# A change to a kernel

A Trainium2 kernel in raw Bass. Each change is traced through the code before it is run; then its result is given, and at the end why.

## The inputs

From the reference program:

~~~python
kernel_name = 'mk_seq_postln_d2_jaxref_r8_158de6'
~~~

The reference program's inputs, by name, type and shape:

~~~text
L0_attn_x: float32 [2, 1024, 128]
L0_attn_W_attn: float32 [128, 384]
L0_attn_b_attn: float32 [384]
L0_attn_W_proj: float32 [128, 128]
L0_attn_b_proj: float32 [128]
L0_attn_score_gain: float32 []
L0_ffn_gate_w: float32 [16, 128]
L0_ffn_Wg: float32 [16, 512, 128]
L0_ffn_Wu: float32 [16, 512, 128]
L0_ffn_Wd: float32 [16, 128, 512]
L0_ffn_Sg: float32 [256, 128]
L0_ffn_Su: float32 [256, 128]
L0_ffn_Sd: float32 [128, 256]
L1_attn_W_dq: float32 [128, 32]
L1_attn_W_uq: float32 [32, 128]
L1_attn_W_dkv: float32 [128, 32]
L1_attn_W_uk: float32 [32, 128]
L1_attn_W_uv: float32 [32, 128]
L1_attn_W_o: float32 [128, 128]
L1_ffn_Wg: float32 [128, 8]
L1_ffn_W1: float32 [8, 128, 256]
L1_ffn_W3: float32 [8, 128, 256]
L1_ffn_W2: float32 [8, 256, 128]
~~~

## The kernel

This version passes the check below. Parts that the changes do not touch are left out, as marked.

~~~python
from contextlib import ExitStack
import concourse.bass as bass
from concourse import mybir
F32 = mybir.dt.float32
BF16 = mybir.dt.bfloat16
F16 = mybir.dt.float16
I32 = mybir.dt.int32
U32 = mybir.dt.uint32
ALU = mybir.AluOpType
ACT = mybir.ActivationFunctionType
AX = mybir.AxisListType
P = 128
B = 2
T = 1024
NT = B * T // P
KT = T // P
H = 16
D = P // H
HQ = 4
NQ = B * H // HQ
BANK = 512
REP = 3
ROWS = REP * REP * D
VW = 32
EPS_LN = 1e-5
STEPS = [(0,)] + [(kt, KT - kt) for kt in range(1, KT // 2)] + [(KT // 2,)]
NS = len(STEPS)
def pieces(s):
    out, at = [], 0
    for kt in STEPS[s]:
        out.append((kt, at, T - kt * P))
        at += T - kt * P
    return out, at
def cut(lo, hi, edges):
    out, at = [], lo
    while at < hi:
        nxt = min(hi, ((at - edges) // BANK + 1) * BANK + edges)
        out.append((at, nxt))
        at = nxt
    return out
def score_cuts(s):
    return [(kt, a, b, kt * P + a - at) for kt, at, n in pieces(s)[0] for a, b in cut(at, at + n, 0)]
def value_cuts(s):
    return [(kt, at + qa - kt * P, qa, qb) for kt, at, n in pieces(s)[0] for qa, qb in cut(kt * P, T, 0)]
def spread(main, extra):
    out, done = [], 0
    for n, item in enumerate(main):
        out.append(item)
        upto = len(extra) * (n + 1) // len(main)
        out += extra[done:upto]
        done = upto
    return out + extra[done:]
def tail_groups():
    out = []
    for i in range(KT - 1):
        w = T - (i + 1) * P
        per, stride = (1, T) if w > BANK else (2, BANK) if w > BANK // 2 else (HQ, w)
        out += [(i, h0, per, stride) for h0 in range(0, HQ, per)]
    return out
TAIL = tail_groups()
# ... lines 61 to 65 left out
STEP_AT = [[job[0] for job in JOBS].index(s) for s in range(NS)] + [NJ]
# ... lines 67 to 74 left out
EVAC_AT = RELU_AT[1, ACT_HEAD]
# ... lines 76 to 78 left out
E0 = 16
I0 = 4 * P
CAP = 2 * B * T // E0
NH = CAP // P
# ... lines 83 to 89 left out
MROWS = ROWS + REP
# ... lines 91 to 93 left out
STACK_DMAS = 1 + REP
# ... lines 95 to 113 left out
def build(nc, a, out):
    with ExitStack() as whole:
        def sem(name):
            return whole.enter_context(nc.semaphore(name))
        def dram(name, shape, dt):
            return nc.dram_tensor(name, shape, dt, kind="Internal").ap()
        def sb(name, shape, dt, scope=whole):
            return scope.enter_context(nc.sbuf_tensor(name, shape, dt))
        q_parts = dram("q_parts", [NQ, D, REP, HQ, T], BF16)
        k_parts = dram("k_parts", [NQ, D, REP, HQ, T], BF16)
        xs_rows = dram("xs_rows", [B * T, XW], F32)
        moe_rows = [dram(f"moe_rows{i}", [B * T, P], F32) for i in range(2)]
        m_rows = dram("m_rows", [NQ, REP, HQ * T], BF16)
        causal_ps = [whole.enter_context(nc.psum_tensor(f"causal_ps{i}", [P, T], F32)) for i in range(2)]
        tail_ps = whole.enter_context(nc.psum_tensor("tail_ps", [P, T], F32))
        acc_ps = whole.enter_context(nc.psum_tensor("acc_ps", [P, T], F32))
        slots = [*causal_ps, tail_ps]
        banks = [t[:, h * BANK:(h + 1) * BANK] for t in (causal_ps[0], causal_ps[1], tail_ps, acc_ps)
# ... lines 132 to 134 left out
        Y = sb("Y", [P, KT, B * P], F32)
# ... lines 136 to 140 left out
        eps_ln = sb("eps_ln", [P, 1], F32)
# ... lines 142 to 146 left out
        pt = sb("pt", [P, 2, REP, T], BF16)
# ... lines 148 to 172 left out
        raised = sb("raised", [P, KT, HQ, D + 2], F32, A)
# ... lines 174 to 186 left out
        raw_sb = sem("raw_sb")
        part_out = [[sem(f"part_out{m}{n}") for n in range(REP)] for m in range(2)]
        v_full = sem("v_full")
        v_sb = sem("v_sb")
# ... lines 191 to 218 left out
        M = ExitStack()
# ... lines 220 to 225 left out
        S = sb("S", [P, NT, E0], F32, M)
# ... lines 227 to 245 left out
        slot = sb("slot", [P, NT * E0], I32, M)
# ... lines 247 to 261 left out
        idx = sb("idx", [P, E0, NH], I32, M)
        G = sb("G", [P, 4, NH, XW], F32, M)
        w_tok = sb("w_tok", [P, 4, NH], F32, M)
# ... lines 265 to 270 left out
        out_e = sb("out_e", [P, 4, NH, P], F32, M)
        M.close()
        N = ExitStack()
        latent = sb("latent", [2 * DC, B * T], F32, N)
        QM = sb("QM", [P, 2, HQ, T], BF16, N)
        KM = sb("KM", [P, 2, HQ, T], BF16, N)
        QE = sb("QE", [P, 2, HQ, T], BF16, N)
        KE = sb("KE", [P, 2, HQ, T], BF16, N)
        EX = sb("EX", [P, 2, HQ, T], F32, N)
        Esb = sb("Esb", [P, T], F32, N)
        projE = EX[:, :, :, :].rearrange("p a h t -> p (a h t)").rearrange("p (m t) -> p m t", t=T)
        mx = sb("mx", [P, 2, HQ, 12], F32, N)
        mxt = sb("mxt", [P, HQ, KT], F32, N)
        mparts = sb("mparts", [HQ * KT, REP, P], BF16, N)
# ... lines 285 to 347 left out
        weights = [sem(f"weights{k}") for k in range(4)]
        g_turned = sem("g_turned")
        g_sb = sem("g_sb")
        up_full = sem("up_full")
        gelu_done = sem("gelu_done")
        hid_done = sem("hid_done")
        down_full = sem("down_full")
        out_sb = sem("out_sb")
        scattered = [sem(f"scattered{i}") for i in range(2)]
        zeros_set = sem("zeros_set")
        zeros_out = sem("zeros_out")
        z_summed = sem("z_summed")
        z_in = [sem(f"z_in{n}") for n in range(CH)]
        w2_in = sem("w2_in")
        lat_full = sem("lat_full")
        lat_sb = sem("lat_sb")
# ... lines 364 to 369 stand in the diff
        mx_full = sem("mx_full")
        m_sb = sem("m_sb")
        m_chain = sem("m_chain")
        m_out = sem("m_out")
        exp_full = sem("exp_full")
        exp_done = sem("exp_done")
        exp_masked = sem("exp_masked")
        exp_summed = sem("exp_summed")
        e_out = sem("e_out")
        e_turned = sem("e_turned")
        e_normed = sem("e_normed")
        e_chain = sem("e_chain")
        f_gate_in = sem("f_gate_in")
        f_logits = sem("f_logits")
        f_max = sem("f_max")
        f_exp = sem("f_exp")
# ... lines 386 to 409 left out
        def _(sp):
            sp.dma_start(w_attn[:, 0:2 * P], a["w_qk"]).then_inc(w_qk_in, 16)
            sp.dma_start(XT[:, 0:T], a["xT"][:, 0:T]).then_inc(xT_in[0], 16)
            sp.dma_start(b_cols[:, :], a["b_cols"]).then_inc(cols_in, 16)
            sp.dma_start(gain[:, :], a["gain"].broadcast_to([P, 1])).then_inc(cols_in, 16)
            sp.dma_start(w_attn[:, 2 * P:3 * P], a["w_v"]).then_inc(wv_in, 16)
            sp.dma_start(b_v[:, :], a["b_attn"][2 * P:3 * P].unsqueeze(0).broadcast_to([P, P])).then_inc(wv_in, 16)
            sp.dma_start(XT[:, T:2 * T], a["xT"][:, T:2 * T]).then_inc(xT_in[1], 16)
            sp.dma_start(w_proj[:, :], a["w_proj"]).then_inc(w_in, 16)
            sp.dma_start(YT[:, 0, 0:P], a["b_proj"].unsqueeze(0).broadcast_to([P, P])).then_inc(w_in, 16)
            sp.dma_start(X[:, :, :], a["x"].rearrange("(i p) c -> p i c", p=P)).then_inc(x_in, 16)
            def store_parts(layer, b):
                for n in range(REP):
                    for m, parts in enumerate((q_parts, k_parts)):
                        sp.wait_ge(part_done, 2 * REP * (B * layer + b) + 2 * n + m + 1)
                        quads = slice(b * (NQ // B), (b + 1) * (NQ // B))
                        sp.dma_start(parts[quads, :, n].rearrange("k d h t -> (k d) h t"), pt[:, m, n, :]
                                     ).then_inc(part_out[m][n], 16)
            def parts_stored(layer, b):
# ... lines 429 to 444 stand in the diff
                load_stack(QS[:, par, :, :], KS[:, par, :, :], g, stack_in[par])
            for b in range(B):
                store_parts(0, b)
                parts_stored(0, b)
                load_quad(b, b)
            for j in range(NQ // 2 - 1):
                sp.wait_ge(step_summed, (2 * j + 1) * NS)
                load_quad(2 * j + 2, 0)
                sp.wait_ge(step_summed, (2 * j + 2) * NS)
                load_quad(2 * j + 3, 1)
            sp.wait_ge(zeros_set, 1)
            sp.dma_start(moe_rows[1].rearrange("(i p) d -> p i d", p=P), Z[:, :, :]).then_inc(zeros_out, 16)
            sp.wait_ge(normed, NQ)
            for dst, src in ((gate_t[:, :], a["gate_t"]), (sg_t[:, :], a["sg_t"]), (su_t[:, :], a["su_t"]),
                             (sd_t[:, :, :], a["sd_t"].rearrange("(k p) d -> p k d", p=P))):
                sp.dma_start(dst, src).then_inc(moe_w_in, 16)
# ... lines 461 to 465 left out
            def one_of(ap, e):
                return ap[e] if isinstance(e, int) else ap[bass.ds(e, 1), :, :].rearrange("o a b -> (o a) b")
# ... lines 468 to 482 left out
                for k in range(4):
                    sp.wait_ge(down_full, 4 * j + k + 1)
                    load_expert(4 * j + 4 + k, k)
            for i in range(2):
                sp.wait_ge(scattered[i], 16 * NH * E0 // 2)
            for n in range(CH):
                for z, rows in zip((Z, Z_odd), moe_rows):
                    sp.dma_start(z[:, n * CT:(n + 1) * CT, :],
                                 rows[n * BANK:(n + 1) * BANK, :].rearrange("(i p) d -> p i d", p=P)).then_inc(z_in[n], 16)
            def load_max(g, par):
                load_stack(QM[:, par, :, :], KM[:, par, :, :], g, max_in[par])
            def store_max(g):
                sp.wait_ge(m_sb, g + 1)
                sp.dma_start(one_of_rows(m_rows, g).rearrange("r (h t) -> h r t", t=P), mparts[:, :, :]).then_inc(m_out, 16)
            def load_exp(g, par):
                sp.wait_ge(m_out, 16 * (g + 1))
# ... lines 499 to 507 stand in the diff
            for par in range(2):
                sp.wait_ge(first_full, len(MAX) * (par + 1))
                load_max(2 + par, par)
                store_max(par)
                load_exp(par, par)
            parts_stored(1, 1)
            for j in range(NQ // 2 - 2):
                for par in range(2):
                    sp.wait_ge(max_full, len(MAX) * (2 * j + 1 + par))
                    load_max(2 * j + 4 + par, par)
                    store_max(2 * j + 2 + par)
                    sp.wait_ge(exp_summed, NS * (2 * j + 1 + par))
                    load_exp(2 * j + 2 + par, par)
            for par in range(2):
                store_max(NQ - 2 + par)
                sp.wait_ge(exp_summed, NS * (NQ - 3 + par))
                load_exp(NQ - 2 + par, par)
            sp.wait_ge(max_full, len(MAX) * (NQ - 2))
# ... lines 526 to 541 left out
        def _(pe):
            pe.wait_ge(w_qk_in, 16)
            for m in range(2 * B):
# ... lines 545 to 548 left out
                for n in range(T // BANK):
                    mm = pe.matmul(causal_ps[m % 2][:, n * BANK:(n + 1) * BANK],
# ... lines 551 to 553 left out
                if m % 2:
                    at_least(pe, v_sb, b)
                    pe.wait_ge(wv_in, 16 * 2)
                    for i in range(KT):
                        mm = pe.matmul(tail_ps[:, i * P:(i + 1) * P], XT[:, b * T + i * P:b * T + (i + 1) * P],
                                       w_attn[:, 2 * P:3 * P], start=True, stop=True)
                    mm.then_inc(v_full, 1)
            for b in range(B):
                pe.wait_ge(corr_ready, b + 1)
                for i in range(KT - 1):
                    mm = pe.matmul(acc_ps[:, b * BANK + i * H:b * BANK + (i + 1) * H],
# ... lines 565 to 567 left out
            pe.wait_ge(rest_done, 2 * REP * (B - 1) + 2)
            pe.wait_ge(v_sb, B)
# ... lines 570 to 576 left out
            def causal(slot, par, s, hh):
                for kt, c0, c1, q0 in score_cuts(s):
                    mm = pe.matmul(slot[:, c0:c1], KS[0:ROWS, par, hh, kt * P:(kt + 1) * P],
                                   QS[0:ROWS, par, hh, q0:q0 + c1 - c0], start=True, stop=True)
                return mm
            def tail(slot, par, s, n):
                i, h0, per, stride = TAIL[n]
                w = T - (i + 1) * P
                for hh in range(h0, h0 + per):
                    at = (hh - h0) * stride
                    for c0, c1 in cut(0, w, 0):
                        mm = pe.matmul(slot[:, at + c0:at + c1], QS[0:ROWS, par, hh, i * P:(i + 1) * P],
                                       KS[0:ROWS, par, hh, (i + 1) * P + c0:(i + 1) * P + c1], start=True, stop=True)
                return mm
            def sums(g, par, s, powered):
                rp, cuts = (par + s) % 2, value_cuts(s)
                def group(k):
                    kt, c0, qa, qb = cuts[k]
# ... lines 595 to 606 left out
                    for hh in range(HQ):
                        src, w = (R4, VS[:, par, kt, hh * VW:(hh + 1) * VW]) if powered else (R1, sum_sel[:, :])
                        last = powered and kt == STEPS[-2 if qb <= BANK else -1][0]
                        mm = pe.matmul(acc_ps[hh * VW:(hh + 1) * VW, qa:qb], w,
                                       src[:, rp, hh, c0:c0 + qb - qa],
                                       start=(kt == 0 and not powered), stop=last, tile_position=(0, hh * VW))
# ... lines 613 to 615 left out
            def turn(g, last=False):
                pe.wait_ge(acc_out, 2 * (g + 1))
                job_drained(pe, g + 1, PREV[TURN_AT + HELD] if not last else -1)
                for i in range(KT):
                    mm = pe.transpose(tail_ps[:, i * P:(i + 1) * P], Ysb[:, i * P:(i + 1) * P], ident[:, :])
                mm.then_inc(turned, 1)
            def quad(g, k, par, first=False):
                pe.wait_ge(stack_in[par], 16 * STACK_DMAS * (k + 1))
                for s in range(NS):
# ... lines 625 to 635 left out
                    at = EVAC_AT - STEP_AT[s] + 2 if s == 1 else 4
                    for job in jobs[:2] + spread(jobs[2:4], early) + jobs[4:at] + spread(jobs[max(at, 4):], late):
# ... lines 638 to 647 left out
            def hold(n, bank):
                for _ in range(n):
                    pe.matmul(banks[bank], pt[:, 0, 0, 0:P], pt[:, 1, 0, 0:BANK], start=True, stop=True)
            def turn_y(layer, n, bank):
# ... lines 652 to 654 left out
                for i in range(CT):
                    t = n * CT + i
                    mm = pe.transpose(banks[bank][:, i * P:(i + 1) * P],
                                      Y[:, t % KT, t // KT * P:(t // KT + 1) * P],
# ... lines 659 to 673 left out
            def turn_x(layer, use):
                for n in range(CH + 1):
                    if n < CH:
                        hold(6, 4 + n)
# ... lines 678 to 684 left out
            def route(n, gate, experts, done, bank=0, first=0):
                for i in range(n * CT, (n + 1) * CT):
                    at = (i - first) * experts
                    mm = pe.matmul(banks[bank][:, at:at + experts], XT[:, i * P:(i + 1) * P], gate[:, :],
                                   start=True, stop=True)
                mm.then_inc(done, 1)
# ... lines 691 to 693 left out
            hold(8, 1)
# ... lines 695 to 702 left out
            with pe.Fori(0, CH) as n:
                for k in range(IS // P):
                    total(3 * n + k)
                    for w, o in ((sg_t, 1), (su_t, 2)):
                        mm = pe.matmul(banks[o + 2 * k], w[:, k * P:(k + 1) * P], XT[:, bass.ds(n * BANK, BANK)],
# ... lines 708 to 716 left out
            with pe.Fori(3 * CH, ROUNDS) as r:
                total(r)
                hold(7, 6)
            pe.wait_ge(found, 1)
            pe.transpose(banks[1][:, 0:P], thr[:, 0:1].bitcast(F32).broadcast_to([P, P]), ident[:, :]
                         ).then_inc(thr_full, 1)
            hold(5, 6)
            pe.wait_ge(marked, 2)
            for c, flag in ((0, above), (1, equal)):
                pe.matmul(banks[2][:, c * 2 * P:(c + 1) * 2 * P], before_t[:, :],
                          flag[:, :, :].rearrange("p i e -> p (i e)"), start=True, stop=False, skip_group_check=True)
                for h in range(2):
# ... lines 729 to 733 left out
                    for n, (cnt, w) in enumerate(more):
                        mm = pe.matmul(banks[2][:, c * 2 * P + h * P:c * 2 * P + (h + 1) * P],
                                       cnt.broadcast_to([P, P]), w[:, :], start=False,
                                       stop=(h == 1 and n == len(more) - 1), skip_group_check=True)
            mm.then_inc(ranked, 1)
            hold(9, 6)
# ... lines 740 to 748 left out
            for q in range(2):
                for h in range(NH):
                    mm = pe.matmul(banks[5][:, (q * NH + h) * 8:(q * NH + h + 1) * 8],
# ... lines 752 to 754 left out
            hold(16, 6)
            pe.wait_ge(idx_sb, 1)
            def turn_tokens(j, k):
                pe.wait_ge(gathered[k], 16 * NH * (j + 1))
# ... lines 759 to 762 left out
                for h in range(NH):
# ... lines 764 to 777 left out
            def expert_down(j, k):
                pe.wait_ge(hid_done, 16 * j + 4 * k + 4)
                if k >= 2 or not isinstance(j, int) or j > 0:
                    pe.wait_ge(out_sb, 4 * j + k - 1)
                for h in range(NH):
# ... lines 783 to 809 left out
                              start=True, stop=True).then_inc(lat_full, 1)
                pe.wait_ge(lat_sb, (b + 1) * CH // B)
            def turn_rows(b):
                for n in range(b * CH // B, (b + 1) * CH // B):
                    pe.wait_ge(ln_x, CH + n + 1)
                    for i in range(CT):
                        mm = pe.transpose(banks[4 + n][:, i * P:(i + 1) * P], X[:, n * CT + i, :], ident[:, :])
                    mm.then_inc(xt_full, 1)
            def queries_or_keys(b, m, dst):
                r0 = DC * m
                for n in range(T // BANK):
                    mm = pe.matmul(dst[:, n * BANK:(n + 1) * BANK], w_up[r0:r0 + DC, 0, :],
                                   latent[r0:r0 + DC, b * T + n * BANK:b * T + (n + 1) * BANK], start=True, stop=True)
                mm.then_inc(proj_full, 1)
            def values(b, dst):
                for i in range(KT):
# ... lines 826 to 831 stand in the diff
                queries_or_keys(0, m, causal_ps[m])
# ... lines 833 to 850 stand in the diff
                    at += w
                return mm
            def max_job(g, par, n):
                at_least(pe, max_done, len(MAX) * (g - 2) + n - 1)
                if n < 2:
                    at_least(pe, m_sb, g)
                    at_least(pe, e_normed, g - 2)
                row_scores(tail_ps[:, n % 2 * BANK:(n % 2 + 1) * BANK], par, n).then_inc(max_full, 1)
            def first_job(g, i):
                i += len(MAX) * g
# ... lines 861 to 866 stand in the diff
                pe.transpose(slot[0:HQ * KT, 0:P], mxt[:, :, :], ident[:, :]).then_inc(mx_full, 1)
            def exp_scores(g, par, s, hh):
                cuts = score_cuts(s)
                def one(n):
# ... lines 871 to 878 stand in the diff
            def exp_sums(g, par, s):
                rp, cuts = (par + s) % 2, value_cuts(s)
                def group(k):
                    kt, c0, qa, qb = cuts[k]
                    if k == 0:
                        pe.wait_ge(exp_masked, HQ * NS * g + HQ * (s + 1))
                        if s == 0:
                            at_least(pe, e_out, g)
                            pe.wait_ge(v_ready, NQ + g + 1)
                    for hh in range(HQ):
                        mm = pe.matmul(acc_ps[hh * VW:(hh + 1) * VW, qa:qb], VS[:, par, kt, hh * VW:(hh + 1) * VW],
                                       EX[:, rp, hh, c0:c0 + qb - qa], start=(kt == 0),
                                       stop=(kt == STEPS[-2 if qb <= BANK else -1][0]), tile_position=(0, hh * VW))
                    if k == len(cuts) - 1:
                        mm.then_inc(exp_summed, 1)
                return [(2 * (qb - qa), lambda k=k: group(k)) for k, (_, _, qa, qb) in enumerate(cuts)]
            def turn_exp(g):
                pe.wait_ge(e_out, g + 1)
                for i in range(KT):
                    mm = pe.transpose(tail_ps[:, i * P:(i + 1) * P], Esb[:, i * P:(i + 1) * P], ident[:, :])
                mm.then_inc(e_turned, 1)
            def run_all(jobs):
                for _, job in jobs:
                    job()
            def among(jobs, extra):
                out, done, passed, total = [], 0, 0, sum(w for w, _ in jobs)
                for w, job in jobs:
                    while done < len(extra) and passed + w / 2 >= total * (done + 0.5) / len(extra):
                        out.append(extra[done])
                        done += 1
                    out.append((w, job))
                    passed += w
                return out + extra[done:]
            def max_part(g, par, s):
# ... lines 913 to 924 stand in the diff
                if part == 0:
                    at_least(pe, e_normed, NQ - 2)
                    if n:
                        pe.wait_ge(yt_sb, CH + n)
                    turn_y(1, n, 4)
                else:
                    if n:
                        pe.wait_ge(z_sb, CH + n)
                    times_w(1, n, 5)
            def exp_quad(g, k, par, with_max, first=False, turn_maxima=True, beside=None):
                pe.wait_ge(exp_in[par], 16 * (STACK_DMAS + 1) * (k + 1))
                if with_max:
                    pe.wait_ge(max_in[par], 16 * STACK_DMAS * (k + 2))
                for hh in range(2):
                    run_all(exp_scores(g, par, 0, hh))
                if first:
                    turn_max(1, acc_ps)
# ... lines 942 to 1041 left out
        def _(act):
            def rests(layer, b, n, m):
                return 2 * REP * b + 2 * n + m + 1 if layer == 0 else 2 * REP * B + 2 * (REP - 1) * b + 2 * (n - 1) + m + 1
            def cut_parts(layer, b, values, rest_of):
                for n in range(REP):
                    for m in range(2):
# ... lines 1048 to 1052 left out
                        src = (causal_ps[m][:, :] if layer and n == 0 else
                               (rest_of if n else values)[:, 2 * b + m, :])
                        act.activation(pt[:, m, n, :], src, ACT.Copy).then_inc(part_done, 1)
# ... lines 1056 to 1063 left out
            def square(g, par, s, h0):
                rp, width = (par + s) % 2, pieces(s)[1]
                if h0 == 0:
# ... lines 1067 to 1071 left out
                act.activation(R4[:, rp, h0:h0 + 2, 0:width], R1[:, rp, h0:h0 + 2, 0:width], ACT.Square
                               ).then_inc(squared, 1)
            def fourth(g, par, s, h0):
                rp, (_, _, n) = (par + s) % 2, pieces(s)[0][0]
                act.wait_ge(squared, 2 * (NS * g + s) + h0 // 2 + 1)
                act.activation(R4[:, rp, h0:h0 + 2, P:n], R4[:, rp, h0:h0 + 2, P:n], ACT.Square
                               ).then_inc(fourth_act, 1)
            def evacuate(g, half):
# ... lines 1080 to 1083 left out
                act.activation(Ysb[:, cols], acc_ps[:, cols], ACT.Copy).then_inc(acc_out, 1)
# ... lines 1085 to 1099 left out
            act.wait_ge(part_done, 2 * REP * B)
# ... lines 1101 to 1106 left out
            for h0 in (0, 2):
                square(NQ - 1, 1, NS - 1, h0)
            for h0 in (0, 2):
                fourth(NQ - 1, 1, NS - 1, h0)
            evacuate(NQ - 1, 0)
            evacuate(NQ - 1, 1)
            def copy_yt(layer, n, bank):
                act.wait_ge(yt_full, CH * layer + n + 1)
                at_least(act, out_full, CH * layer + n - 1 if n > 1 else 0)
                act.activation(YT[:, n % 2, :], banks[bank], ACT.Copy).then_inc(yt_sb, 1)
            def deviation(layer, n):
                act.wait_ge(ln_var, CH * layer + n + 1)
                act.activation(spread_sb[:, 0, n * CT:(n + 1) * CT], mean_var[:, n * CT:(n + 1) * CT, 1], ACT.Sqrt,
                               bias=eps_ln[:, 0:1]).then_inc(ln_std, 1)
            def copy_xt(layer, n):
                act.wait_ge(xt_full, CH * layer + n + 1)
                bank = XT2_BANK[n] if layer == 2 else 4 + n
                act.activation(XT[:, n * BANK:(n + 1) * BANK], banks[bank], ACT.Copy).then_inc(xt_sb, 1)
# ... lines 1125 to 1139 left out
            act.wait_ge(masks_ready, 4)
            for i in range(NT):
                if i % (NT // 2) == 0:
                    act.wait_ge(hot_hi_ready, i // (NT // 2) + 1)
                act.activation(hot_hi[:, i, :], hot_hi[:, i, :], ACT.Copy, scale=token[:, i:i + 1]).then_inc(token_hot, 1)
            def gelu_expert(j, k):
                for m in range(I0 // P):
                    act.wait_ge(up_full, 16 * j + 4 * k + m + 1)
                    if k > 0 or not isinstance(j, int) or j > 0:
                        act.wait_ge(hid_done, 16 * j + 4 * k + m - 3)
                    act.activation(act_e[:, m, :], banks[2 + m][:, 0:CAP], ACT.Gelu).then_inc(gelu_done, 1)
            for k in range(4):
                gelu_expert(0, k)
            with act.Fori(1, E0 // 4) as j:
                for k in range(4):
                    gelu_expert(j, k)
# ... lines 1156 to 1161 stand in the diff
            copy_xt(1, 1)
            deviation(1, 2)
            copy_latent(0)
            copy_latent(1)
            deviation(1, 3)
            cut_parts(1, 0, projE, projE)
            copy_xt(1, 2)
            copy_xt(1, 3)
            copy_latent(2)
# ... lines 1171 to 1179 stand in the diff
                        act.wait_ge(rest_done, rests(1, 1, n, m))
                    else:
                        act.wait_ge(raw_sb, m + 1)
                    act.wait_ge(part_out[m][n], 16 * (B + 1))
                    act.activation(pt[:, m, n, :], projE[:, 2 + m, :], ACT.Copy).then_inc(part_done, 1)
                    act.wait_ge(part_done, 2 * REP * (B + 1) + 2 * n + m + 1)
                    act.dma_start(parts[NQ // B:NQ, :, n].rearrange("k d h t -> (k d) h t"), pt[:, m, n, :]
                                  ).then_inc(part_out[m][n], 16)
            def exps_of(g, par, s, hh):
                rp, width = (par + s) % 2, pieces(s)[1]
                act.wait_ge(exp_full, HQ * NS * g + HQ * s + hh + 1)
                if hh == 0:
                    at_least(act, exp_summed, NS * g + s - 1)
                act.activation(EX[:, rp, hh, 0:width], causal_ps[hh % 2][:, 0:width], ACT.Exp,
                               scale=float(D) ** -0.5).then_inc(exp_done, 1)
            def exp_evacuate(g):
                act.wait_ge(exp_summed, NS * (g + 1))
                at_least(act, e_turned, g)
                act.activation(Esb[:, :], acc_ps[:, :], ACT.Copy).then_inc(e_out, 1)
# ... lines 1199 to 1253 left out
        def _(dve):
# ... lines 1255 to 1259 left out
            dve.memset(eps_ln[:, :], EPS_LN)
# ... lines 1261 to 1265 left out
            dve.memset(sum_sel[:, D + 1:D + 2], 1.0)
# ... lines 1267 to 1270 left out
            def take_rests(layer, b, rests, values=None):
                for n in range(REP - 1):
                    for m in range(2):
                        rest = rests[:, 2 * b + m, :]
                        dve.wait_ge(part_done, 2 * REP * (B * layer + b) + 2 * n + m + 1)
                        src = (values[m][:, :] if layer else values[:, 2 * b + m, :]) if n == 0 else rest
                        dve.tensor_tensor(rest, src, pt[:, m, n, :],
                                          ALU.subtract).then_inc(rest_done, 1)
            for b in range(B):
                q, k = proj[:, 2 * b, :], proj[:, 2 * b + 1, :]
                dve.wait_ge(proj_full, 2 * b + 1)
                dve.tensor_scalar(q, causal_ps[0][:, :], b_cols[:, 0:1], gain_sign[:, :],
                                  ALU.add, ALU.mult).then_inc(rest_done, 1)
                dve.wait_ge(proj_full, 2 * b + 2)
                link(dve.tensor_scalar(k, causal_ps[1][:, :], b_cols[:, 1:2], 0.0, ALU.add, ALU.add,
# ... lines 1286 to 1291 left out
                dve.tensor_tensor(Y[:, :, b * P:(b + 1) * P], tail_ps[:, :].rearrange("p (i c) -> p i c", c=P),
                                  b_v[:, :].unsqueeze(1).broadcast_to([P, KT, P]), ALU.add).then_inc(v_sb, 1)
                dve.tensor_reduce(k_tiles[:, b, :], k.rearrange("p (i t) -> p i t", t=P), AX.X, ALU.add
                                  ).then_inc(key_sums, 1)
            def take_corr():
                dve.wait_ge(corr_full, B)
                for b in range(B):
                    ins = dve.tensor_copy(corr[:, b * (NQ // B):(b + 1) * (NQ // B), 0:KT - 1, :],
                                          acc_ps[:, b * BANK:b * BANK + (KT - 1) * H].rearrange(
                                              "p (i k h) -> p k i h", i=KT - 1, h=HQ))
                ins.then_inc(corr_full, 1)
            def keep(par, s, hh, slot):
                rp, width = (par + s) % 2, pieces(s)[1]
                return dve.tensor_scalar(R1[:, rp, hh, 0:width], slot[:, 0:width], 0.0, None, ALU.max)
            def add_up(par, n, slot):
                i, h0, per, stride = TAIL[n]
                w = T - (i + 1) * P
                return dve.tensor_reduce(tails[:, par, i, h0:h0 + per],
                                         slot[:, 0:per * stride].rearrange("p (h w) -> p h w", w=stride)[:, :, 0:w],
# ... lines 1311 to 1321 left out
            def y_of(g):
                heads = slice(HQ * D * g, HQ * D * (g + 1)) if isinstance(g, int) else bass.ds(g * (HQ * D), HQ * D)
                return Y[:, :, heads].rearrange("p i (h d) -> p i h d", d=D)
            def corr_of(g):
                if isinstance(g, int):
                    return corr[:, g, :, :]
                return corr[:, bass.ds(g, 1), :, :].rearrange("p o i h -> p (o i) h")
            def lift(g):
                got = tail_ps[:, :].rearrange("p (i h w) -> p i h w", i=KT, w=VW)
                dve.wait_ge(turned, g + 1)
                at_least(dve, normed, g)
                dve.tensor_copy(raised[:, :, :, :], got[:, :, :, 0:D + 2]).then_inc(lifted, 1)
            def normalise(g, par, n):
# ... lines 1335 to 1340 left out
                if n == 1:
                    ins = dve.scalar_tensor_tensor(sums, raised[:, :, :, D + 1], 2.0, sums, ALU.mult, ALU.add)
# ... lines 1343 to 1350 left out
                elif n == 6:
                    ins = dve.scalar_tensor_tensor(den, z4, 1e-6, raised[:, :, :, D], ALU.mult, ALU.add)
                elif n == 7:
                    ins = dve.reciprocal(w, den)
                else:
                    dve.tensor_tensor(y_of(g), raised[:, :, :, 0:D],
                                      w.unsqueeze(3).broadcast_to([P, KT, HQ, D]), ALU.mult).then_inc(normed, 1)
# ... lines 1358 to 1411 left out
            dve.tensor_tensor(S[:, :, :], got, row1[:, :].unsqueeze(2).broadcast_to([P, NT, E0]),
# ... lines 1413 to 1416 left out
            dve.tensor_tensor(S[:, :, :], S[:, :, :], row3[:, :].unsqueeze(2).broadcast_to([P, NT, E0]),
# ... lines 1418 to 1425 left out
            def search_round(r, between=None):
# ... lines 1427 to 1439 left out
                dve.tensor_tensor(cand[:, :], two_bits[:, :], thr[:, 0:1].broadcast_to([P, 4]),
# ... lines 1441 to 1445 left out
            def shared_out(n):
                dve.wait_ge(sh_down, n + 1)
                dve.tensor_tensor(Z[:, bass.ds(n * CT, CT), :], X[:, bass.ds(n * CT, CT), :],
# ... lines 1449 to 1463 left out
            for flag, op in ((above, ALU.is_gt), (equal, ALU.is_equal)):
                dve.tensor_tensor(flag[:, :, :], S[:, :, :], thr_t[:, :].unsqueeze(1).broadcast_to([P, NT, E0]), op
# ... lines 1466 to 1473 left out
            link(dve.scalar_tensor_tensor(slot[:, :], rank_a[:, :], big, rank_b[:, :], ALU.add, ALU.add))
            dve.tensor_scalar(slot_hi[:, :], slot[:, :], 4, None, ALU.logical_shift_right)
            link(dve.tensor_scalar(slot_lo[:, :], slot[:, :], 15, None, ALU.bitwise_and))
# ... lines 1477 to 1480 left out
            for h in range(2):
                for hot_x, digit, ready in ((hot_hi, hi_f, hot_hi_ready), (hot_lo, lo_f, hot_lo_ready)):
                    dve.tensor_tensor(hot_x[:, :, :].rearrange("p i (e s) -> p (i e) s", s=16)[:, h * half:(h + 1) * half, :],
                                      digit[:, h * half:(h + 1) * half].unsqueeze(2).broadcast_to([P, half, 16]),
                                      iota16[:, :].unsqueeze(1).broadcast_to([P, half, 16]), ALU.is_equal
                                      ).then_inc(ready, 1)
            dve.wait_ge(listed, 1)
            for q in range(2):
# ... lines 1489 to 1491 left out
                for h in range(NH):
                    ins = dve.tensor_tensor(turned_l[:, q, h, :, :], own_hi[:, :, :],
                                            lists[:, q, h * 8:(h + 1) * 8].unsqueeze(1).broadcast_to([P, 16, 8]),
# ... lines 1495 to 1497 left out
            dve.tensor_copy(idx[:, :, :].rearrange("p (q e) h -> p q h e", q=2),
                            banks[5][:, 0:2 * NH * 8].rearrange("p (q h e) -> p q h e", q=2, e=8)).then_inc(idx_sb, 1)
            def take_tokens(j, k):
# ... lines 1501 to 1504 left out
                w_col = G[:, k, :, col:col + 1] if isinstance(j, int) else G[:, k, :, bass.ds(col, 1)]
                dve.tensor_copy(w_tok[:, k, :].unsqueeze(2), w_col)
# ... lines 1507 to 1514 left out
            def weigh(j, k):
                dve.wait_ge(down_full, 4 * j + k + 1)
                if not isinstance(j, int) or j > 0:
                    dve.wait_ge(scattered[k % 2], 16 * NH * (2 * j + k // 2 - 1))
                for h in range(NH):
                    ins = dve.tensor_scalar(out_e[:, k, h, :], banks[6 + k % 2][:, h * P:(h + 1) * P],
                                            w_tok[:, k, h:h + 1], None, ALU.mult)
                ins.then_inc(out_sb, 1)
# ... lines 1523 to 1552 left out
            take_rests(1, 0, projE, causal_ps)
            dve.wait_ge(v_full, B + 1)
            dve.tensor_copy(Y[:, :, 0:P], tail_ps[:, :].rearrange("p (i c) -> p i c", c=P)).then_inc(v_sb, 1)
            def row_max_of(g, par, n):
                half = n % 2
                dve.wait_ge(max_full, len(MAX) * (g - 2) + n + 1)
                maxima(par, n, tail_ps[:, half * BANK:(half + 1) * BANK], dve.tensor_reduce, ALU.max, negate=True
                       ).then_inc(max_done, 1)
            def parts_of_max(g, par):
# ... lines 1562 to 1572 left out
                src = (acc_ps if isinstance(g, int) and g < 2 else tail_ps)[0:HQ * KT, 0:P]
# ... lines 1574 to 1581 left out
            def exp_normalise(g):
                got = tail_ps[:, :].rearrange("p (i h w) -> p i h w", i=KT, w=VW)
                d3 = den[:, :].rearrange("p (i h) -> p i h", h=HQ)
                dve.wait_ge(e_turned, g + 1)
                dve.reciprocal(d3, got[:, :, :, D]).then_inc(e_chain, 1)
                dve.wait_ge(e_chain, g + 1)
                dve.tensor_tensor(y_of(g), got[:, :, :, 0:D],
                                  d3.unsqueeze(3).broadcast_to([P, KT, HQ, D]), ALU.mult).then_inc(e_normed, 1)
# ... lines 1590 to 1621 left out
            def gate_logits(b, bank):
# ... lines 1623 to 1626 left out
                dve.tensor_tensor(GG[:, tiles, :], got1, rowF[:, 0, tiles].unsqueeze(2).broadcast_to([P, KT, E1]),
                                  ALU.subtract).then_inc(f_max, 1)
            def gate_probs(b):
# ... lines 1630 to 1633 left out
                link(dve.tensor_tensor(GG[:, tiles, :], GG[:, tiles, :],
                                       rowF[:, 2, tiles].unsqueeze(2).broadcast_to([P, KT, E1]), ALU.mult))
            def gate_compare(b):
                tiles = slice(b * KT, (b + 1) * KT)
                mine = GG[:, tiles, :].unsqueeze(3).broadcast_to([P, KT, E1, E1])
                other = GG[:, tiles, :].unsqueeze(2).broadcast_to([P, KT, E1, E1])
# ... lines 1640 to 1642 left out
            def gate_weights(b):
                tiles = slice(b * KT, (b + 1) * KT)
                one, two = cmp_a[:, tiles, :, :], cmp_b[:, tiles, :, :]
                low = lower[:, :, :].unsqueeze(1).broadcast_to([P, KT, E1, E1])
# ... lines 1647 to 1653 left out
                link(dve.tensor_tensor(WT[:, :, tiles], GW[:, tiles, :].rearrange("p i e -> p e i"),
                                       rowF[:, 1, tiles].unsqueeze(1).broadcast_to([P, E1, KT]), ALU.mult))
# ... lines 1656 to 1716 left out
        def _(pool):
# ... lines 1718 to 1722 left out
            pool.memset(VS[:, :, :, :].rearrange("p a i (h w) -> p (a i h) w", w=VW)[:, :, D:D + 1], 1.0
# ... lines 1724 to 1726 left out
            for d in range(D):
                if d:
                    pool.wait_ge(own_done, d)
                pool.affine_select(out=own_head[:, :], in_=own_head[:, :], compare_op=ALU.not_equal, fill=1.0,
                                   base=-HQ * d, pattern=[[-HQ * D, H // HQ], [-1, HQ]], channel_multiplier=1
                                   ).then_inc(own_done if d < D - 1 else upto_ready, 1)
            def take_v(g, par):
                heads = slice(HQ * D * g, HQ * D * (g + 1)) if isinstance(g, int) else bass.ds(g * (HQ * D), HQ * D)
                pool.tensor_copy(VS[:, par, :, :].rearrange("p i (h w) -> p i h w", w=VW)[:, :, :, 0:D],
                                 Y[:, :, heads].rearrange("p i (h d) -> p i h d", d=D)).then_inc(v_ready, 1)
            def quad(g, par, last=False):
                for s in range(NS):
# ... lines 1739 to 1743 left out
                    pool.tensor_tensor(holder[:, :], eps_ln[:, :], eps_ln[:, :], ALU.add)
                    for _, at, _ in pieces(s)[0]:
                        pool.affine_select(out=R4[:, rp, :, at:at + P], in_=R4[:, rp, :, at:at + P], compare_op=ALU.is_ge,
                                           fill=0.0, base=0, pattern=[[0, HQ], [1, P]], channel_multiplier=-1
                                           ).then_inc(masked, 1)
                    for n, (_, at, width) in enumerate(pieces(s)[0]):
                        cols = slice(at, at + (width if n else P))
# ... lines 1751 to 1753 left out
            def sum_later_keys(b):
# ... lines 1755 to 1761 left out
                pool.tensor_tensor(k_heads[:, b, :, :], k_after[:, b, :].unsqueeze(2).broadcast_to([P, KT - 1, H]),
                                   own_head[:, :].unsqueeze(1).broadcast_to([P, KT - 1, H]), ALU.mult
# ... lines 1764 to 1767 left out
            pool.wait_ge(v_sb, 1)
            take_v(0, 0)
            sum_later_keys(1)
            pool.wait_ge(v_sb, B)
# ... lines 1772 to 1774 left out
            pool.tensor_tensor(X[:, :, :], X[:, :, :], YT[:, 0, 0:P].unsqueeze(1).broadcast_to([P, NT, P]),
# ... lines 1776 to 1812 left out
            def gather(e):
                if e >= 4:
                    pool.wait_ge(g_sb, e - 3)
                for h in range(NH):
                    pool.indirect_dma_start(out=G[:, e % 4, h, :], out_offset=None, in_=xs_rows,
                                            in_offset=bass.IndirectOffsetOnAxis(ap=idx[:, e, h:h + 1].bitcast(U32), axis=0)
                                            ).then_inc(gathered[e % 4], 16)
            def scatter(e):
                pool.wait_ge(out_sb, e + 1)
                if e >= 2:
                    pool.wait_ge(scattered[e % 2], 16 * NH * (e // 2))
                for h in range(NH):
                    pool.indirect_dma_start(out=moe_rows[e % 2], in_=out_e[:, e % 4, h, :], in_offset=None,
                                            out_offset=bass.IndirectOffsetOnAxis(ap=idx[:, e, h:h + 1].bitcast(U32), axis=0),
                                            compute_op=ALU.add).then_inc(scattered[e % 2], 16)
# ... lines 1828 to 1838 left out
            for i in range(2):
                pool.wait_ge(scattered[i], 16 * NH * E0 // 2)
# ... lines 1841 to 1844 left out
            pool.wait_ge(v_sb, B + 1)
# ... lines 1846 to 1849 left out
            pool.memset(KE[64:96, :, :, :], 1.0).then_inc(ones_set, 1)
            pool.wait_ge(ones_set, 1)
            for n in range(REP - 1):
                for m in range(2):
                    rest = projE[:, 2 + m, :]
                    pool.wait_ge(part_done, 2 * REP * (B + 1) + 2 * n + m + 1)
                    pool.tensor_tensor(rest, rest, pt[:, m, n, :], ALU.subtract).then_inc(rest_done, 1)
            def hide_later(g, par, take=True):
                for s in range(NS):
                    for hh in range(HQ):
                        pool.wait_ge(exp_done, HQ * NS * g + HQ * s + hh + 1)
                        pool.tensor_tensor(pacer[:, par, s, hh:hh + 1], eps_ln[:, :], eps_ln[:, :], ALU.add)
                        for _, at, _ in pieces(s)[0]:
                            diag = EX[:, (par + s) % 2, hh, at:at + P]
                            ins = pool.affine_select(out=diag, in_=diag, compare_op=ALU.is_ge, fill=0.0, base=0,
# ... lines 1865 to 1870 left out
            pool.wait_ge(v_sb, 2 * B)
# ... lines 1872 to 1881 left out
def _column_major(a):
    return a.reshape(a.shape[0], -1, HQ, D).transpose(0, 1, 3, 2).reshape(a.shape[0], -1)
# ... lines 1884 to 1911 left out
def kernel(**inputs):
# ... lines 1913 to 1917 left out
    for name, (source, lay) in _INS.items():
        arr = _np.ascontiguousarray(lay(_np.asarray(inputs[source])))
        arrays[f"in_{name}"] = arr
        aps[name] = nc.dram_tensor(f"in_{name}", arr.shape, mybir.dt.from_np(arr.dtype), kind="ExternalInput").ap()
# ... lines 1922 to 1925 left out
~~~

## The check

Each version is built for the chip and then run in the instruction-level simulator with its race detector on. The run must end, and the outputs must be finite and agree with the reference within bounds. A version can fail by a data race, a semaphore race, a deadlock, NaN or inf, wrong values, a read of memory that it has not written, or a refusal by the build. The simulator fills memory that was never written with NaN and refuses most reads of bytes that still belong to an earlier tile.

## Change 1, to the kernel above

~~~diff
--- before.py
+++ after.py
@@ -364,6 +364,8 @@
         max_in = [sem(f"max_in{i}") for i in range(2)]
         exp_in = [sem(f"exp_in{i}") for i in range(2)]
         ones_set = sem("ones_set")
+        pads_set = sem("pads_set")
+        half_in = sem("half_in")
         max_full = sem("max_full")
         max_done = sem("max_done")
         mx_ready = sem("mx_ready")
@@ -429,16 +431,16 @@
                 for m in range(2):
                     for n in range(REP):
                         sp.wait_ge(part_out[m][n], 16 * (B * layer + b + 1))
-            def load_stack(q_stack, k_stack, g, done):
+            def load_stack(q_stack, k_stack, g, done, h0=0, h1=HQ):
                 q, k = [(parts[g] if isinstance(g, int) else
-                         parts[bass.ds(g, 1), :, :, :, :].rearrange("o d r h t -> (o d) r h t")).rearrange("d r h t -> d r (h t)")
+                         parts[bass.ds(g, 1), :, :, :, :].rearrange("o d r h t -> (o d) r h t"))[:, :, h0:h1, :].rearrange("d r h t -> d r (h t)")
                         for parts in (q_parts, k_parts)]
-                sp.dma_start(q_stack[0:ROWS, :, :].rearrange("p h t -> p (h t)"),
-                             q.rearrange("d r x -> (d r) x").unsqueeze(1).broadcast_to([D * REP, REP, HQ * T])
+                sp.dma_start(q_stack[0:ROWS, h0:h1, :].rearrange("p h t -> p (h t)"),
+                             q.rearrange("d r x -> (d r) x").unsqueeze(1).broadcast_to([D * REP, REP, (h1 - h0) * T])
                              ).then_inc(done, 16)
                 for n in range(REP):
-                    sp.dma_start(k_stack[n:ROWS:REP, :, :].rearrange("p h t -> p (h t)"),
-                                 k[:, n:n + 1, :].broadcast_to([D, REP, HQ * T])).then_inc(done, 16)
+                    sp.dma_start(k_stack[n:ROWS:REP, h0:h1, :].rearrange("p h t -> p (h t)"),
+                                 k[:, n:n + 1, :].broadcast_to([D, REP, (h1 - h0) * T])).then_inc(done, 16)
             def one_of_rows(dram_ap, g):
                 return dram_ap[g] if isinstance(g, int) else dram_ap[bass.ds(g, 1), :, :].rearrange("o a b -> (o a) b")
             def load_quad(g, par):
@@ -499,9 +501,11 @@
                 load_stack(QE[:, par, :, :], KE[:, par, :, :], g, exp_in[par])
                 sp.dma_start(QE[ROWS:MROWS, par, :, :].rearrange("r h t -> r (h t)"), one_of_rows(m_rows, g)
                              ).then_inc(exp_in[par], 16)
+            sp.wait_ge(pads_set, 4)
             store_parts(1, 0)
             parts_stored(1, 0)
-            load_max(0, 0)
+            load_stack(QM[:, 0, :, :], KM[:, 0, :, :], 0, half_in, 0, HQ // 2)
+            load_stack(QM[:, 0, :, :], KM[:, 0, :, :], 0, max_in[0], HQ // 2, HQ)
             sp.wait_ge(first_full, 1)
             load_max(1, 1)
             sp.wait_ge(ones_set, 1)
@@ -826,6 +830,9 @@
                     mm = pe.matmul(dst[:, i * P:(i + 1) * P], latent[DC:2 * DC, b * T + i * P:b * T + (i + 1) * P],
                                    w_up[DC:2 * DC, 1, :], start=True, stop=True)
                 mm.then_inc(v_full, 1)
+            for i in range(2):
+                pe.wait_ge(scattered[i], 16 * NH * E0 // 2)
+            hold(20, 0)
             turn_rows(0)
             latent_of(0)
             for m in range(2):
@@ -833,18 +840,15 @@
             values(0, tail_ps)
             turn_rows(1)
             latent_of(1)
-            queries_or_keys(1, 0, acc_ps)
             pe.wait_ge(rest_done, 2 * REP * B + 2)
-            queries_or_keys(1, 1, causal_ps[1])
             pe.wait_ge(v_sb, B + 1)
-            values(1, tail_ps)
             def row_scores(slot, par, n):
                 hh, c = MAX[n]
                 at = 0
                 for i, k0, w in MAX_JOBS[c][1]:
                     diag = k0 + w == (i + 1) * P
-                    mm = pe.matmul(slot[:, at:at + w], QM[0:ROWS, par, hh, i * P:(i + 1) * P],
-                                   KM[0:ROWS, par, hh, k0:k0 + w], start=True, stop=not diag, skip_group_check=True)
+                    mm = pe.matmul(slot[:, at:at + w], QM[:, par, hh, i * P:(i + 1) * P],
+                                   KM[:, par, hh, k0:k0 + w], start=True, stop=not diag, skip_group_check=True)
                     if diag:
                         mm = pe.matmul(slot[:, at + w - P:at + w], mask[:, :], identb[:, :],
                                        start=False, stop=True, skip_group_check=True)
@@ -861,6 +865,7 @@
                 at_least(pe, first_max, i - 5)
                 row_scores(banks[i % 6], g, i % len(MAX)).then_inc(first_full, 1)
                 if i == len(MAX) + FIRST_TURN - 1:
+                    pe.wait_ge(v_sb, 2 * B)
                     turn_max(0, acc_ps)
             def turn_max(g, slot=tail_ps):
                 pe.wait_ge(mx_ready, g + 1)
@@ -871,8 +876,8 @@
                     kt, c0, c1, q0 = cuts[n]
                     if n == 0:
                         at_least(pe, exp_done, HQ * NS * g + HQ * s + hh - 1)
-                    mm = pe.matmul(causal_ps[hh % 2][:, c0:c1], KE[0:MROWS, par, hh, kt * P:(kt + 1) * P],
-                                   QE[0:MROWS, par, hh, q0:q0 + c1 - c0], start=True, stop=True)
+                    mm = pe.matmul(causal_ps[hh % 2][:, c0:c1], KE[:, par, hh, kt * P:(kt + 1) * P],
+                                   QE[:, par, hh, q0:q0 + c1 - c0], start=True, stop=True)
                     if n == len(cuts) - 1:
                         mm.then_inc(exp_full, 1)
                 return [(c1 - c0, lambda n=n: one(n)) for n, (_, c0, c1, _) in enumerate(cuts)]
@@ -913,12 +918,18 @@
                 return [(0, lambda n=n: max_job(g, par, n)) for n in range(MAX_AT[s], MAX_AT[s + 1])]
             pe.wait_ge(masks_ready, 5)
             for g in range(2):
-                pe.wait_ge(max_in[g], 16 * STACK_DMAS)
+                pe.wait_ge(max_in[1] if g else half_in, 16 * STACK_DMAS)
                 for i in range(len(MAX)):
-                    if (g, i) == (0, 2):
+                    if (g, i) == (0, 12):
+                        queries_or_keys(1, 0, acc_ps)
+                    if (g, i) == (0, 18):
+                        pe.wait_ge(raw_sb, 1)
+                        queries_or_keys(1, 1, acc_ps)
+                    if (g, i) == (0, 20):
+                        pe.wait_ge(max_in[0], 16 * STACK_DMAS)
+                    if (g, i) == (0, 24):
                         pe.wait_ge(raw_sb, 2)
-                    if (g, i) == (0, 4):
-                        pe.wait_ge(v_sb, 2 * B)
+                        values(1, acc_ps)
                     first_job(g, i)
             pe.wait_ge(first_max, 2 * len(MAX))
             def project_first(n, part):
@@ -1156,6 +1167,11 @@
             def copy_latent(n):
                 act.wait_ge(lat_full, n + 1)
                 act.activation(latent[:, n * BANK:(n + 1) * BANK], banks[4 + n][0:2 * DC, :], ACT.Copy).then_inc(lat_sb, 1)
+            act.wait_ge(out_sb, E0)
+            for rows in (QM[64:P, :, :, :], KM[64:P, :, :, :], QE[64:P, :, :, :], KE[96:P, :, :, :]):
+                words = rows.rearrange("p a h t -> p (a h t)").bitcast(F32)
+                act.activation(words, eps_ln[P - words.shape[0]:P, 0:1].broadcast_to(list(words.shape)), ACT.Copy,
+                               scale=0.0).then_inc(pads_set, 1)
             deviation(1, 0)
             deviation(1, 1)
             copy_xt(1, 0)
@@ -1171,9 +1187,9 @@
             copy_latent(3)
             for m in range(2):
                 act.wait_ge(proj_full, 2 * (B + 1) + m + 1)
-                act.activation(projE[:, 2 + m, :], (acc_ps, causal_ps[1])[m][:, :], ACT.Copy).then_inc(raw_sb, 1)
+                act.activation(projE[:, 2 + m, :], acc_ps[:, :], ACT.Copy).then_inc(raw_sb, 1)
             act.wait_ge(v_full, 2 * B)
-            act.activation(Y[:, :, P:2 * P], tail_ps[:, :].rearrange("p (i c) -> p i c", c=P), ACT.Copy).then_inc(v_sb, 1)
+            act.activation(Y[:, :, P:2 * P], acc_ps[:, :].rearrange("p (i c) -> p i c", c=P), ACT.Copy).then_inc(v_sb, 1)
             for n in range(REP):
                 for m, parts in enumerate((q_parts, k_parts)):
                     if n:
~~~

### Trace

1. The hunks in order.
 - Semaphores `pads_set` and `half_in` are added.
 - `load_stack` gets `h0, h1` and slices heads on both the DRAM and SBUF sides.
 - SP waits `pads_set >= 4`. Quad 0's max stack is loaded in two halves, on `half_in` and `max_in[0]`.
 - PE waits for both `scattered` totals, then `hold(20, 0)` writes bank 0.
 - `queries_or_keys(1, 0/1)` and `values(1)` move into the first-job loop, all in `acc_ps`.
 - `row_scores` and `exp_scores` contract over all 128 partitions of QM/KM and QE/KE.
 - `turn_max(0, acc_ps)` is preceded by `v_sb >= 4`.
 - ACT waits `out_sb >= E0`, then writes QM, KM, QE on partitions 64-127 and KE on 96-127, and increments `pads_set`.
 - ACT reads `acc_ps` for both raw copies and for the values.

2. `load_stack` shapes. D = 8, REP = 3, ROWS = 72. With h0 = 0, h1 = 2 the source is [8, 3, 2, 1024] -> [8, 3, 2048] -> [24, 2048], broadcast to [24, 3, 2048]. The destination is 72 partitions by 2048. The strides of d and r still merge (r = 4096, d = 3*4096). Default calls are unchanged. Closed.

3. Counts. The first half gives 1 + REP = 4 DMAs, so `half_in` = 64. The second gives `max_in[0]` = 64. PE waits 16 * STACK_DMAS = 64 on each. Later `max_in[par] >= 64 * (k + 2)` still counts the first load as 64. Closed.

4. Is head 2 read before `(g, i) == (0, 20)`? The table `MAX` is left out. By the causal widths, each head has six full banks of scores plus remainders 128, 256, 384 twice. If one reduction covers equal widths that fit one bank together, that is 10 jobs per head, so job 20 is the first of head 2. The table itself would decide; nothing printed contradicts it.

5. PSUM moves. First jobs use `banks[i % 6]`, which are causal and tail. `acc_ps` is banks 6 and 7. `turn_rows(1)` and `latent_of(1)` use banks 6 and 7, and `pe.wait_ge(lat_sb, ...)` covers their last read. At i = 12 `queries_or_keys(1, 0, acc_ps)` raises `proj_full` to 7, and ACT copies it (`raw_sb` 1). At i = 18 PE waits for that and writes the keys; ACT makes `raw_sb` 2. At i = 24 PE waits for 2 and writes values; `v_full` 4 leads to `v_sb` 4. `turn_max(0, acc_ps)` comes after `pe.wait_ge(v_sb, 2 * B)`. The causal tensors are protected by `rest_done` 14, and tail by `v_sb` 3. Closed.

6. Deadlock? First job i needs `first_max` i - 5 from DVE. DVE's printed work before the maxima is `take_rests(1, 0)` and the Y copy, both fed by batch 0. ACT's chain to `v_sb` 4 needs `proj_full` 7 and 8, and those need first jobs and, for 8, ACT's own `raw_sb` 1. SP waits `pads_set`, which needs ACT at `out_sb` 16; that needs no later SP action. No cycle appears.

7. Pad contents. `words` has 8192 bf16 = 4096 fp32 per partition, and the input is `eps_ln[64:128]` or `[96:128]`. A finite value times 0.0 is 0. KE 64-95 is 1.0 from Pool, and QE 75-127 is 0, so the product adds 0. KM and QM 72-127 are both 0. SP's loads come after `pads_set`, so PE's stack waits also cover the pads. Values are right. Starts at 64 and 96 are legal quadrants.

8. `hold(20, 0)`: it reads `pt`, which ACT rewrites only after `proj_full` from later matmuls. Bank 0's expert readers finished before the last scatters. Closed.

9. Who else holds the bytes of QM, KM, QE and KE when ACT writes the pads? `M.close()` comes immediately before `N = ExitStack()`, so N's tensors reuse M's addresses. `latent` takes 2048 * 4 = 8 KiB. QM, KM, QE and KE are 2*4*1024*2 = 16 KiB each, so they cover 8 to 72 KiB from N's start. The pads touch that whole range on partitions 64-127, KE's part on 96-127 only.

10. Is everything in M finished at `act.wait_ge(out_sb, E0)`? `weigh` increments `out_sb` once per expert, so 16 means DVE has written all `out_e`. The readers of `out_e` are the scatters: `pool.wait_ge(out_sb, e + 1)` and then `indirect_dma_start(... in_=out_e[:, e % 4, h, :] ... ap=idx[:, e, h:h + 1] ...)`. For e = 15 (j = 3, k = 3), `weigh` waited `scattered[1] >= 32 * (6 + 1 - 1)` = 192, that is odd experts 1 to 11. Experts 13 and 15 on parity 1 are not ordered. For e = 14 the wait is likewise 192, leaving 12 and 14. Scatter 15 cannot even be issued until `out_sb` is 16, the value that releases ACT. It then also waits for scatter 13. So its reads of `out_e[:, 3]` and `idx[:, 15]` fall after the release, with nothing between them and the ACT writes.

11. Does another ACT wait cover this? Before the pads ACT runs only `gelu_expert`, which waits on `up_full` and `hid_done`. The new `scattered` waits are on PE and do not hold ACT. Batch-1 latent writes were ordered by `ln_x`, after SP's `scattered` and `z_in`; the pads precede `deviation(1, 0)` and have no such wait.

12. Do `idx` or `out_e` lie in 8 to 72 KiB? M's list is partly left out. S and slot take 1 KiB each. `hot_hi` and `hot_lo` hold 16 * 256 elements, at least 8 KiB each in a 2-byte type, but their places are unprinted. If they stand before `idx`, `idx` starts past 18 KiB. G takes 32 * XW bytes, and `out_e` 4 KiB at M's end. An `idx` or `out_e` wholly outside a 64 KiB span looks unlikely, though the exact offsets cannot be formed.

13. Weighing. Shapes, PSUM reuse, counts and zero padding hold. The pads on ACT are released by `out_sb` 16 while the last scatters still read `out_e` and `idx` from the closed scope M. The Trainium skill says that a DMA's completion semaphore is what shows it has finished, and `out_sb` says nothing of that. A data race between ACT's pad writes and the scatters' reads is the forecast. The open point is the left-out offsets.

Verdict before the run: it fails with a data race (chance of passing: 35 in 100).

### Result

The version failed with a data race.

~~~text
RaceCondition: Single-core race (core 0)
WRITE(QE) without proper synchronization with prior op READ(idx) that updates scattered0 to 208, but this WRITE only waited on scattered0 >= 192.
Prior Instruction I-9871 :  PL DMACopy out=[dt.float32@moe_rows0_set:[[128, 2048], [1, 128]]] in=[dt.float32@out_e_set:[[1024, 128], [1, 128]], dt.uint32@idx_set+24:[[32, 128], [1, 1]], R[Pool_last_index_9869]] queue=qPoolDynamic mode=Copy oob_is_err=True cce_op=AluOpType.add single_packet=False ant_dge_precooked=False  update:S[scattered0]+=16
Current Instruction I-5662 : ACT Activation out=[dt.float32@QE_set+262144:[[4096, 64], [1, 4096]]] in=[dt.float32@eps_ln_set+64:[[1, 64], [0, 4096]], 0, 0, 0] func=ActivationFunctionType.Copy  update:S[pads_set]++1
~~~

## Trying a fix

Step 10 found this fault. `QE_set+262144` is the pad on partitions 64-127; `idx_set+24` is expert 12's first scatter, raising `scattered0` from 192 to 208, while `out_sb` 16 orders only 192. ACT must wait for the full 256 on each parity before writing the pads.

~~~diff
--- before.py
+++ after.py
@@ -1169,4 +1169,6 @@
                 act.activation(latent[:, n * BANK:(n + 1) * BANK], banks[4 + n][0:2 * DC, :], ACT.Copy).then_inc(lat_sb, 1)
             act.wait_ge(out_sb, E0)
+            for i in range(2):
+                act.wait_ge(scattered[i], 16 * NH * E0 // 2)
             for rows in (QM[64:P, :, :, :], KM[64:P, :, :, :], QE[64:P, :, :, :], KE[96:P, :, :, :]):
                 words = rows.rearrange("p a h t -> p (a h t)").bitcast(F32)
~~~

Each parity carries eight experts with two scatters of 16, so 256 covers every read of `idx` and `out_e` before any of the four pad writes. The scatters need no later ACT action, so no new cycle appears. What remains is a fault this race hid: the left-out `MAX` order behind job 20, or a left-out consumer of `acc_ps`. Both look likely to hold. Chance of passing: 86 in 100.

The patched version passed the check.

The run bears out that completion of the scatters is the missing order, though the message names `scattered0` alone; the patched version was not run on a chip. It cures the fault at its source. It gives up the overlap of the pads with the last scatters, and makes `act.wait_ge(out_sb, E0)` redundant. The run does not show that each of the four pads needs both waits.

## Why change 1 failed

Issuing a DMA, or letting it be issued, does not free what it reads for an engine's write: an order after its completion semaphore does. That rule comes from the message and from the Trainium skill's DMA page. Before the change the printed writes into these stacks, SP's loads and Pool's memset of ones, came after those engines' own waits for both `scattered` totals.

A chip can be harmed (not run): an overwritten `idx` entry becomes 0, and the scatter adds to row 0 of `moe_rows`.

The trace in hindsight. Step 10 decided it, with its "leaving 12 and 14". Steps 4 and 12 rested on left-out lines: `MAX` is unprinted, and the overlap of `idx` was left open. The message settles that `idx` shares bytes with the `QE` pad; by step 9's sizes `QE` is 40 to 56 KiB from the start of `N`. The patched version's pass supports step 4's head-2 wait at job 20. Whether `out_e` also overlaps a pad stays open. Step 11's remark on `ln_x` and batch-1 latent rests partly on left-out lines, but PE's new `scattered` waits give that order in print.

To carry over. When an early write goes into a scope that reuses a closed scope's bytes, check that it is ordered after every use of the old tensors. For a DMA that means its completion, its index tensor included, and not only the semaphore that lets it be issued.
